# A change to a kernel

A Trainium2 kernel in raw Bass. Each change is traced through the code before it is run; then its result is given, and at the end why.

## The inputs

From the reference program:

~~~python
kernel_name = 'mk_seq_postln_d1_jaxref_r4_98ecc4'
~~~

The reference program's inputs, by name, type and shape:

~~~text
L0_attn_hidden: float32 [8, 512, 512]
L0_attn_time_decay: float32 [512]
L0_attn_time_first: float32 [512]
L0_attn_time_mix_key: float32 [1, 1, 512]
L0_attn_time_mix_value: float32 [1, 1, 512]
L0_attn_time_mix_receptance: float32 [1, 1, 512]
L0_attn_Wk: float32 [512, 512]
L0_attn_Wv: float32 [512, 512]
L0_attn_Wr: float32 [512, 512]
L0_attn_Wo: float32 [512, 512]
L0_ffn_router_w: float32 [8, 512]
L0_ffn_down_w: float32 [8, 16, 512]
L0_ffn_up_w: float32 [8, 512, 16]
~~~

## The kernel

This version passes the check below. Parts that the changes do not touch are left out, as marked.

~~~python
# ... lines 1 to 3 stand in the diff
F32 = mybir.dt.float32
F32R = mybir.dt.float32r
ALU = mybir.AluOpType
ACT = mybir.ActivationFunctionType
AX = mybir.AxisListType
NB, T, H = 8, 512, 512
C = H // 128
NT = T // 128
E, I = 8, 16
EI = E * I
HD = EI + E
U = NB * C
# ... lines 16 to 22 stand in the diff
        def sb(name, shape, dt=F32):
            return ctx.enter_context(nc.sbuf_tensor(name, shape, dt))
        def bank(name, n=1):
            return ctx.enter_context(nc.psum_tensor(name, [128, 512 * n], F32))
        def sem(name):
            return ctx.enter_context(nc.semaphore(name))
        WKH, WKL = sb("WKH", [128, C, H], F32R), sb("WKL", [128, C, H], F32R)
        WVH, WVL = sb("WVH", [128, C, H], F32R), sb("WVL", [128, C, H], F32R)
        WRH, WRL = sb("WRH", [128, C, H], F32R), sb("WRL", [128, C, H], F32R)
        WO = sb("WO", [128, C, H])
        DR = sb("DR", [128, C, HD])
        UP = sb("UP", [128, H])
# ... lines 35 to 41 stand in the diff
        KT = [sb(f"KT{i}", [128, T]) for i in range(NKT)]
        KH, KL = sb("KH", [128, C, T], F32R), sb("KL", [128, C, T], F32R)
# ... lines 44 to 53 stand in the diff
        AGT = sb("AGT", [128, T])
        GS = sb("GS", [128, 3, NT * E])
        GM = sb("GM", [128, 3, NT])
        ST, MV = sb("ST", [128, NT, 6]), sb("MV", [128, NT, 2])
# ... lines 58 to 74 stand in the diff
        spare = EX[1][:, :, :].rearrange("p a t -> p (a t)")
        def step_of(t):
# ... lines 77 to 80 left out
        class Part:
            def __init__(self, k):
# ... lines 83 to 89 stand in the diff
                self.s1, self.s2 = (x[:, i, EI * lo:EI * hi] for i in range(2))
                self.gt, self.eq = (x[:, 2, o + E * E * lo:o + E * E * hi] for o in (0, 256))
# ... lines 92 to 106 stand in the diff
            n = t % NT
            o = HD * (n % 2) + (0 if t // NT == LAST else 512 * (n // 2))
            return PARTS[step_of(t)].hidden_at[:, o:o + HD]
        def up_at(t):
            b, n = divmod(t, NT)
            if b == LAST:
                return (PX[0][:, :], PX[1][:, :], PY[:, 0:512], PY[:, 512:1024])[n]
            return PX[(n + 1) % 2][:, :]
# ... lines 115 to 122 stand in the diff
        SLOTS = range(U)
        def unit(u):
            return 0 <= u < U
        def batch(b):
            return 0 <= b < NB
        @block.sync
        def _(eng):
            def load_xt(b, c):
                if b:
                    eng.wait_ge(q["kt"], 3 * C * (b - 1) + 2 * C + c + 1)
                eng.dma_start(XT[:, c, 1:T + 1], xt[b, 128 * c:128 * c + 128, :]).then_inc(q[f"xt{c}"], 16)
# ... lines 134 to 138 left out
            def store(b, n):
                eng.wait_ge(q["nrm2"], NT * b + n + 1)
                eng.dma_start(out[b, 128 * n:128 * n + 128, :], XN[b % 2][:, n, :]).then_inc(q[f"out{n}"], 16)
            def load_w(dst, src, s):
                eng.dma_start(dst[:, :, :], src.rearrange("(c p) n -> p c n", p=128)).then_inc(q[s], 16)
            eng.dma_start(VEC[:, :, :], vec).then_inc(q["vec"], 16)
# ... lines 145 to 155 left out
            for i in range(2):
                eng.wait_ge(q["lw"], i + 2)
# ... lines 158 to 172 left out
        def _(eng):
            def whole(dst, stage, u, which):
                o = slice(128 * u, 128 * u + 128)
                eng.wait_ge(q[f"ws{which}"], 16)
                for c in range(C):
# ... lines 178 to 215 stand in the diff
                if n == 0:
# ... lines 217 to 225 stand in the diff
                for c in range(C):
                    last = eng.matmul(projected_at(t), RW[(C * b + c) % NRW][:, 128 * n:128 * n + 128], WO[:, c, :],
                                      start=(c == 0), stop=(c == C - 1))
                last.then_inc(q["wo_"], 1)
            def turn(t):
                b, n = divmod(t, NT)
                if t == 0:
                    eng.wait_ge(q["idn"], 1)
# ... lines 234 to 241 left out
                for c in range(C):
                    last = eng.transpose(x_turned_at(t)[:, 128 * c:128 * c + 128],
                                         XN[b % 2][:, n, 128 * c:128 * c + 128], IDN[:, :])
                last.then_inc(q["tr"], 1)
            def hidden(t):
# ... lines 247 to 254 left out
                for c in range(C):
                    last = eng.matmul(hidden_at(t), turned_x(b)[:, c, 128 * n:128 * n + 128], DR[:, c, :],
                                      start=(c == 0), stop=(c == C - 1))
                last.then_inc(q["h"], 1)
            def ffn_turn(k):
                p = PARTS[k]
                eng.wait_ge(q["agd"], k + 1)
                if p.b == LAST:
                    eng.wait_ge(q["res"], NT * LAST + 3 + k - LAST)
                for n in range(p.n):
                    o = slice(128 * n, 128 * n + 128)
                    last = eng.transpose(p.turned_at[:, o], p.s2[:, o], IDN[:, :])
                last.then_inc(q["agt"], 1)
# ... lines 268 to 281 left out
            eng.wait_ge(q["z0"], 1)
            for _ in range(5):
                eng.matmul(PY[:, 0:512], RW[0][:, 0:128], RW[0][:, :], start=True, stop=True)
            for s in SLOTS:
# ... lines 286 to 293 stand in the diff
                            turn(t2 + n + 2)
                        hidden(t2 + n)
                if j == 3 and one:
# ... lines 297 to 304 stand in the diff
                if j == 1 and two:
                    turn(t2)
# ... lines 307 to 316 stand in the diff
                    ffn_up(t2)
                    ffn_up(t2 + 1)
            t5, t6, t7 = (NT * (LAST - i) for i in (2, 1, 0))
# ... lines 320 to 328 left out
        def _(eng):
            eng.preload_act_table_set(TABLES)
# ... lines 331 to 383 stand in the diff
            def normalise(b, n):
                eng.wait_ge(q["nm"], 2 * b + n // 2 + 1)
                act("nrm", XN[b % 2][:, n, :], XN[b % 2][:, n, :], ACT.Identity,
                    bias=NM1[:, n:n + 1], scale=RS1[:, n:n + 1])
            def squares(b, i):
                eng.wait_ge(q["mu2"], 2 * b + i + 1)
                eng.wait_ge(q["agt"], min(b + 1, LAST))
                eng.wait_ge(q["lv2"], b)
                if b == LAST:
                    eng.wait_ge(q["sq2"], NT * b)
                for n in (2 * i, 2 * i + 1):
                    act("sq2", X1T[:, n, :], XN[b % 2][:, n, :], ACT.Square, bias=MU2[:, n:n + 1],
                        accum_out=SQ[:, n:n + 1])
            def rstd2(k):
# ... lines 398 to 404 stand in the diff
            def turned(t):
                b, n = divmod(t, NT)
                eng.wait_ge(q["tr"], t + 1)
                if n == 0:
                    if b == LAST:
                        eng.wait_ge(q["lo"], 3 * C * NB)
                    else:
                        eng.wait_ge(q["agt"], b)
                act("x1t", turned_x(b)[:, :, 128 * n:128 * n + 128],
                    x_turned_at(t).rearrange("p (c t) -> p c t", c=C), ACT.Copy)
            def ffn_copy(k):
# ... lines 416 to 419 left out
                a = p.n // 2
                act("hc", p.hs.rearrange("p (a n) h -> p a (n h)", a=a),
# ... lines 422 to 440 stand in the diff
                eng.wait_ge(q["up_"], NT * min(k, LAST))
                act("agc", p.agt, p.turned_at, ACT.Copy)
            eng.wait_ge(q["vec"], 16)
            act("etd", NTD, VEC[:, 0, :], ACT.Exp)
            for i, (stage, high) in enumerate(((X1T, WKH), (XN[0], WVH), (XN[1], WRH))):
# ... lines 446 to 449 left out
                act("hw", high[:, :, :], stage[:, :, :], ACT.Copy)
                highs(0, i)
# ... lines 452 to 494 stand in the diff
                    ffn_mid(b - 2)
# ... lines 496 to 503 stand in the diff
                          (turned, t7), (turned, t7 + 1), (ffn_mid, LAST - 1), (ffn_out, LAST - 1), (ffn_copy, LAST),
                          (rstd, LAST, 1), (normalise, LAST, 2), (ffn_in, LAST), (turned, t7 + 2), (turned, t7 + 3),
# ... lines 506 to 511 left out
        def _(eng):
            def scan_max(u):
# ... lines 514 to 572 stand in the diff
                    i = C * (2 * b + which) + c
                    if i >= 2 * C + NKT:
                        eng.wait_ge(q["lo"], C * (3 * ((i - NKT) // (2 * C))) + (i - NKT) % (2 * C) + 1)
                eng.scalar_tensor_tensor(out=full(b, which, c), in0=D[:, c, :], scalar=VEC[:, 2 + which, c:c + 1],
                                         in1=XT[:, c, 0:T], op0=ALU.mult, op1=ALU.add).then_inc(q["kt"], 1)
# ... lines 578 to 580 left out
            def residual(t):
# ... lines 582 to 585 left out
                eng.tensor_tensor(xn, xn, projected_at(t), ALU.add).then_inc(q["res"], 1)
            def stats(t):
                b, n = divmod(t, NT)
                eng.wait_ge(q["res"], t + 1)
                eng.bn_stats(ST[:, n, :], XN[b % 2][:, n, :]).then_inc(q["st"], 1)
            def moments(t):
                b, n = divmod(t, NT)
                eng.wait_ge(q["st"], t + 1)
                eng.wait_ge(q["lv"], 2 * b)
                eng.bn_aggr(MV[:, n, :], ST[:, n, :]).then_inc(q["ag"], 1)
            def offsets(b, i):
# ... lines 597 to 600 left out
                eng.scalar_tensor_tensor(out=NM1[:, o], in0=MV[:, o, 0], scalar=-1.0, in1=RS1[:, o],
                                         op0=ALU.mult, op1=ALU.mult).then_inc(q["nm"], 1)
            def residual2(t):
# ... lines 604 to 610 left out
            def mean2(b, i):
# ... lines 612 to 615 left out
            def offsets2(k):
# ... lines 617 to 624 left out
            def gate_max(k):
# ... lines 626 to 628 left out
            def gate_less(k):
                p = PARTS[k]
                eng.wait_ge(q["gm"], k + 1)
                eng.tensor_tensor(p.tiled(p.gs[0]), p.hs[:, :, EI:HD], over(p.gm[0], p.n), ALU.subtract)\
                   .then_inc(q["gd"], 1)
            def gate_top(k):
# ... lines 635 to 637 left out
                gt, eq = (g.rearrange("p (n e f) -> p n e f", n=p.n, e=E) for g in (p.gt, p.eq))
                tri = TRI[:, :].rearrange("p (e f) -> p e f", e=E).unsqueeze(1).to_broadcast([128, p.n, E, E])
                def total():
                    eng.wait_ge(q["gx"], k + 1)
                    eng.tensor_reduce(p.gm[1], p.tiled(p.gs[0]), AX.X, ALU.add).then_inc(q["gs"], 1)
                def inverse():
                    eng.wait_ge(q["gs"], k + 1)
                    eng.reciprocal(p.gm[2], p.gm[1]).then_inc(q["gr"], 1)
                def weights():
# ... lines 647 to 649 left out
                def equal():
                    eng.wait_ge(q["gw"], k + 1)
                    eng.tensor_tensor(eq, pick(2), pick(3), ALU.is_equal).then_inc(q["ge"], 1)
                def greater():
                    eng.tensor_tensor(gt, pick(2), pick(3), ALU.is_gt).then_inc(q["gt"], 1)
                def earlier():
# ... lines 656 to 658 left out
                    eng.tensor_tensor(eq, eq, tri, ALU.mult).then_inc(q["gq"], 1)
                def ahead():
                    eng.wait_ge(q["gq"], k + 1)
                    eng.wait_ge(q["gt"], k + 1)
                    eng.tensor_tensor(p.gt, p.gt, p.eq, ALU.add).then_inc(q["ga"], 1)
                def rank():
                    eng.wait_ge(q["ga"], k + 1)
                    eng.tensor_reduce(p.tiled(p.gs[2]), gt, AX.X, ALU.add).then_inc(q["gk"], 1)
                def top():
                    eng.wait_ge(q["gk"], k + 1)
# ... lines 669 to 683 stand in the diff
                eng.wait_ge(q["gg"], k + 1)
                a, o = (s.rearrange("p (n i) -> p n i", i=I) for s in (p.s1, p.s2))
                eng.tensor_tensor(o, a, p.gs[2].unsqueeze(2).to_broadcast([128, p.n * E, I]), ALU.mult)\
                   .then_inc(q["agd"], 1)
            def slot(s):
# ... lines 689 to 744 stand in the diff
            scan_max(0)
            lead(0)
            mixes(0, 2)
            def low_weights(i):
                stage, high, low = stages[i]
                eng.wait_ge(q["hw"], i + 1)
                eng.tensor_tensor(low[:, :, :], stage[:, :, :], high[:, :, :].bitcast(F32), ALU.subtract)\
                   .then_inc(q["lw"], 1)
# ... lines 753 to 758 left out
                    f(*a)
            t5, t6, t7 = (NT * (LAST - i) for i in (2, 1, 0))
# ... lines 761 to 780 stand in the diff
                f(*a)
        @block.gpsimd
        def _(eng):
            def difference(b, c):
                if b == 0 and c == 0:
                    eng.wait_ge(q["cm"], 1)
                eng.wait_ge(q[f"xt{c}"], 16 * (b + 1))
                if b == 1:
                    eng.wait_ge(q["r"], 2)
                if b:
                    eng.wait_ge(q["lo"], 3 * C * (b - 1) + 2 * C + c + 1)
                eng.tensor_tensor(D[:, c, :], XT[:, c, 1:T + 1], XT[:, c, 0:T], ALU.subtract).then_inc(q["d"], 1)
            def lows(b, which, chunks=range(C)):
                hi, lo = ((KH, KL), (VH, VL), (RH, RL))[which]
                for c in chunks:
                    i = C * (3 * b + which) + c
                    eng.wait_ge(q["hi"], i + 1)
# ... lines 798 to 813 stand in the diff
                eng.tensor_scalar(xn, xn, RS1[:, n:n + 1], NM1[:, n:n + 1], ALU.mult, ALU.add)\
                   .then_inc(q["nrp"], 1)
            def normalise2(k):
# ... lines 817 to 822 left out
            eng.memset(XT[:, :, 0:1], 0.0).then_inc(q["cm"], 1)
            eng.memset(IDN[:, :], 0.0).then_inc(q["cm"], 1)
            eng.wait_ge(q["cm"], 2)
            eng.affine_select(out=IDN[:, :], in_=IDN[:, :], compare_op=ALU.not_equal, fill=1.0, base=0,
                              pattern=[[-1, 128]], channel_multiplier=1).then_inc(q["idn"], 1)
            for c in range(C):
                difference(0, c)
            lows(0, 0)
            lows(0, 1)
# ... lines 832 to 840 stand in the diff
                if j == 1 and batch(b - 3):
# ... lines 842 to 859 stand in the diff
def kernel(L0_attn_hidden, L0_attn_time_decay, L0_attn_time_first, L0_attn_time_mix_key,
           L0_attn_time_mix_value, L0_attn_time_mix_receptance, L0_attn_Wk, L0_attn_Wv, L0_attn_Wr,
# ... lines 862 to 889 left out
~~~

## The check

Each version is built for the chip and then run in the instruction-level simulator with its race detector on. The run must end, and the outputs must be finite and agree with the reference within bounds. A version can fail by a data race, a semaphore race, a deadlock, NaN or inf, wrong values, a read of memory that it has not written, or a refusal by the build. The simulator fills memory that was never written with NaN and refuses most reads of bytes that still belong to an earlier tile. The race detector takes semaphore waits and drains, with what follows from them, as order. Queue order serves between TensorE's matmuls and transposes, except in the row-tile case below; on another engine it does not order a compute instruction's write after an earlier compute instruction's read, whatever the distance. It also counts as data races, when nothing orders them, two engines on one PSUM bank and 32-partition quadrant, reads included; two matmuls from different row tiles of one tiling mode into one bank and quadrant; and two Pool instructions in which different Q7 cores both read or both write the same 16 partitions, the cores being counted from each operand's start partition. A wait on an engine's compute instruction covers its earlier compute instructions. Most reads of SBUF or PSUM bytes last written under another tensor's name are refused, padding included.

## Change 1, to the kernel above

~~~diff
--- before.py
+++ after.py
@@ -1,3 +1,4 @@
+import math
 from contextlib import ExitStack
 import concourse.bass as bass
 from concourse import mybir
@@ -16,7 +17,12 @@
 NEG = -1e38
 EPS = 1e-5
 NKT = 3
-NRW = 7
+NRW = 9
+LEAD = 24.0
+TAIL = 60.0
+MID = 20.0
+E_TAIL = math.exp(-TAIL)
+E_BACK = math.exp(MID - TAIL)
 TABLES = "natural_log_exp_and_others"
 def rwkv_moe_postln(nc, x, xt, vec, wk, wv, wr, wo, dr, up, tri, out):
     with ExitStack() as ctx:
@@ -35,7 +41,7 @@
         IDN = sb("IDN", [128, 128])
         TRI = sb("TRI", [128, E * E])
         VEC = sb("VEC", [128, 5, C])
-        CST = sb("CST", [128, 6, C])
+        CST = sb("CST", [128, 4, C])
         XT = sb("XT", [128, C, T + 1])
         XN = [sb(f"XN{i}", [128, NT, H]) for i in range(2)]
         D = sb("D", [128, C, T])
@@ -44,10 +50,10 @@
         VH, VL = sb("VH", [128, C, T], F32R), sb("VL", [128, C, T], F32R)
         RH, RL = sb("RH", [128, C, T], F32R), sb("RL", [128, C, T], F32R)
         M = sb("M", [128, T + 1])
-        EX = [sb(f"EX{i}", [128, 4, T]) for i in range(2)]
+        EX = [sb(f"EX{i}", [128, 2, T]) for i in range(2)]
         NUM, DEN = sb("NUM", [128, T + 1]), sb("DEN", [128, T + 1])
-        TT = [sb(f"TT{i}", [128, T]) for i in range(2)]
-        NN = [sb(f"NN{i}", [128, T]) for i in range(2)]
+        NU, DQ = sb("NU", [128, T]), sb("DQ", [128, T])
+        SCR = sb("SCR", [128, C, T])
         RW = [sb(f"RW{i}", [128, T]) for i in range(NRW)]
         X1T = sb("X1T", [128, C, T])
         HS = sb("HS", [128, NT, HD])
@@ -58,17 +64,16 @@
         SUM, SQ, MU2 = sb("SUM", [128, NT]), sb("SQ", [128, NT]), sb("MU2", [128, NT])
         LV1, RS1, NM1 = sb("LV1", [128, NT]), sb("RS1", [128, NT]), sb("NM1", [128, NT])
         LV2, RS2, NM2 = sb("LV2", [128, NT]), sb("RS2", [128, NT]), sb("NM2", [128, NT])
-        PK, PR = bank("PK"), bank("PR")
-        PV = [bank("PV0"), bank("PV1")]
+        PK = [bank("PK0"), bank("PK1")]
+        PV, PR = bank("PV"), bank("PR")
         PY = bank("PY", 2)
         PX = [bank("PX0"), bank("PX1")]
-        TD, TF, NTD, CC, NCC = (CST[:, i, :] for i in range(5))
-        ONE, EPC = CST[:, 5, 0:1], CST[:, 5, 1:2]
+        TD, NTD, CC, QB = (CST[:, i, :] for i in range(4))
         def full(b, which, c):
             if which == 2:
                 return D[:, c, :]
             if b == 0:
-                return (TT + NN)[c][:, :] if which else EX[1][:, c, :]
+                return RW[1 + c][:, :] if which else SCR[:, c, :]
             return KT[(C * (2 * b + which) + c) % NKT][:, :]
         LAST = NB - 1
         STEPS = [(b, 0, NT) for b in range(LAST)] + [(LAST, 0, NT // 2), (LAST, NT // 2, NT)]
@@ -83,7 +88,7 @@
                 self.b, lo, hi = STEPS[k]
                 self.tiles, self.n = range(lo, hi), hi - lo
                 tail = self.b == LAST
-                x = EX[0] if tail else X1T
+                x = SCR if tail else X1T
                 hs = spare[:, 0:NT * HD].rearrange("p (n h) -> p n h", n=NT) if tail else HS
                 gs = spare[:, 640:736].rearrange("p (i e) -> p i e", i=3) if tail else GS
                 gm = spare[:, 768:780].rearrange("p (i n) -> p i n", i=3) if tail else GM
@@ -92,15 +97,15 @@
                 self.hs = hs[:, lo:hi, :]
                 self.gs = [gs[:, i, E * lo:E * hi] for i in range(3)]
                 self.gm = [gm[:, i, lo:hi] for i in range(3)]
-                self.agt = (TT[0] if tail else AGT)[:, 128 * lo:128 * hi]
-                self.hidden_at = (PK, PR)[lo // 2] if tail else PY
-                self.turned_at = (PV[lo // 2] if tail else PX[0])[:, 0:128 * (hi - lo)]
+                self.agt = (DQ if tail else AGT)[:, 128 * lo:128 * hi]
+                self.hidden_at = (PK[0], PR)[lo // 2] if tail else PY
+                self.turned_at = ((PV, PK[1])[lo // 2] if tail else PX[0])[:, 0:128 * (hi - lo)]
             def tiled(self, a):
                 return a.rearrange("p (n h) -> p n h", n=self.n)
         PARTS = [Part(k) for k in range(len(STEPS))]
         def projected_at(t):
             b, n = divmod(t, NT)
-            return (PK, PR, PV[0], PV[1])[n][:, :] if b == LAST else PY[:, 512 * (t % 2):512 * (t % 2) + 512]
+            return (PK[0], PR, PV, PK[1])[n][:, :] if b == LAST else PY[:, 512 * (t % 2):512 * (t % 2) + 512]
         def x_turned_at(t):
             return PY[:, 512 * (t % 2):512 * (t % 2) + 512] if t // NT == LAST else PX[t % 2][:, :]
         def hidden_at(t):
@@ -115,8 +120,8 @@
         def sems(names):
             return {n: sem("s_" + n) for n in names.split()}
         q = sems("vec ws0 ws1 ws2 wo dr up tri out0 out1 out2 out3 xt0 xt1 xt2 xt3 xn0 xn1 xn2 xn3 xm0 xm1 xm2 xm3 "
-                 "cst cm idn etd td cc hw lw z0 z1 "
-                 "d kt hi lo k v r m w rl ex1 ex2 den p dd num a bb c e ab n t g ln q f rw "
+                 "cm idn etd td cc hw lw z0 "
+                 "d kt hi lo k v r kc vc rc m w rl eb ea eq den p num bb c e rr t g ln f rw "
                  "wo_ res st ag lv rs nm nrm nrp tr x1t h hc gx gm gd gr gs gw gt ge gq ga gk gg "
                  "sa se sl sn sq sg sh agd agt agc up_ res2 mu2 sq2 lv2 rs2 nm2 nrm2")
         block = ctx.enter_context(nc.Block())
@@ -178,38 +183,37 @@
                     eng.wait_ge(q["kt"], C * which + c + 1)
                     last = eng.matmul(dst[:, :], stage[:, c, o], full(0, which, c), start=(c == 0), stop=(c == C - 1))
                 return last
-            def split(dst, weights, high, low, u, which):
+            def split(dst, weights, high, low, u, which, freed):
                 b, j = divmod(u, C)
                 o = slice(128 * j, 128 * j + 128)
                 wh, wl = weights
                 first = j == 0 if b else u == 1 + which // 2
                 if first and b == 0:
                     eng.wait_ge(q["hw"], which + 1)
-                if first:
-                    eng.wait_ge(q["hi"], C * (3 * b + which + 1))
-                for c in range(C):
-                    eng.matmul(dst[:, :], wh[:, c, o], high[:, c, :], start=(c == 0), stop=False)
-                if first and b == 0:
                     eng.wait_ge(q["lw"], which + 1)
                 for c in range(C):
+                    if first:
+                        eng.wait_ge(q["hi"], C * (3 * b + which) + c + 1)
+                    eng.matmul(dst[:, :], wh[:, c, o], high[:, c, :], start=(c == 0), stop=False)
                     eng.matmul(dst[:, :], wl[:, c, o], high[:, c, :], start=False, stop=False)
-                if first:
-                    eng.wait_ge(q["lo"], C * (3 * b + which + 1))
-                for c in range(C):
+                    if first:
+                        eng.wait_ge(q["lo"], C * (3 * b + which) + c + 1)
                     last = eng.matmul(dst[:, :], wh[:, c, o], low[:, c, :], start=False, stop=(c == C - 1))
+                    if j == C - 1 and c < C - 1:
+                        last.then_inc(q[freed], 1)
                 return last
             def key(u):
-                eng.wait_ge(q["rl"], 4 * u)
-                last = split(PK, (WKH, WKL), KH, KL, u, 0) if u else whole(PK, X1T, u, 0)
+                if u >= 2:
+                    eng.wait_ge(q["num"], u - 1)
+                last = split(PK[u % 2], (WKH, WKL), KH, KL, u, 0, "kc") if u else whole(PK[0], X1T, u, 0)
                 last.then_inc(q["k"], 1)
             def value(u):
-                if u >= 2:
-                    eng.wait_ge(q["c"], u - 1)
-                last = split(PV[u % 2], (WVH, WVL), VH, VL, u, 1) if u else whole(PV[0], XN[0], u, 1)
+                eng.wait_ge(q["c"], u)
+                last = split(PV, (WVH, WVL), VH, VL, u, 1, "vc") if u else whole(PV, XN[0], u, 1)
                 last.then_inc(q["v"], 1)
             def rec(u):
-                eng.wait_ge(q["n"], u)
-                last = split(PR, (WRH, WRL), RH, RL, u, 2) if u > 1 else whole(PR, XN[1], u, 2)
+                eng.wait_ge(q["rw"], u)
+                last = split(PR, (WRH, WRL), RH, RL, u, 2, "rc") if u > 1 else whole(PR, XN[1], u, 2)
                 last.then_inc(q["r"], 1)
             def project(t):
                 b, n = divmod(t, NT)
@@ -217,9 +221,7 @@
                     eng.wait_ge(q["rw"], C * (b + 1))
                     if b == 0:
                         eng.wait_ge(q["wo"], 16)
-                if b == LAST:
-                    eng.wait_ge(q["c"], U)
-                elif n == 0:
+                if n == 0 and b < LAST:
                     eng.wait_ge(q["hc"], b)
                 elif n >= 2:
                     eng.wait_ge(q["res"], t - 1)
@@ -286,8 +288,7 @@
                 b, j = divmod(s, C)
                 t1, t2, t3 = (NT * (b - i) for i in (1, 2, 3))
                 one, two, three = (batch(b - i) for i in (1, 2, 3))
-                if unit(s):
-                    key(s)
+                key(s)
                 if j == 2 and two:
                     for n in range(NT):
                         if n < 2:
@@ -297,8 +298,9 @@
                     project(t1 + 1)
                 if j == 1 and two:
                     project(t2 + 3)
-                if unit(s):
-                    value(s)
+                if j == 0 and two:
+                    project(t2 + 2)
+                value(s)
                 if j == 0 and three:
                     ffn_up(t3 + 2)
                     ffn_up(t3 + 3)
@@ -307,10 +309,7 @@
                     turn(t2 + 1)
                 if j == 3 and two:
                     ffn_turn(b - 2)
-                if j == 0 and two:
-                    project(t2 + 2)
-                if unit(s):
-                    rec(s)
+                rec(s)
                 if j == 2 and one:
                     project(t1)
                 if j == 3 and two:
@@ -331,53 +330,49 @@
             def act(s, *a, **k):
                 eng.activation(*a, **k).then_inc(q[s], 1)
             def decay_gates(u):
-                j, w, ex = u % C, PK[:, :], EX[u % 2]
+                j, w, ex = u % C, PK[u % 2], EX[u % 2]
                 eng.wait_ge(q["w"], u + 1)
                 if u >= 2:
-                    eng.wait_ge(q["a"], u - 1)
-                    eng.wait_ge(q["g"], u - 1)
+                    eng.wait_ge(q["num"], u - 1)
+                    eng.wait_ge(q["bb"], u - 1)
+                    eng.wait_ge(q["e"], u - 1)
                 if u == 0:
                     eng.wait_ge(q["cc"], 2)
-                act("rl", ex[:, 0, :], w, ACT.Relu, bias=NCC[:, j:j + 1])
-                act("rl", ex[:, 1, :], w, ACT.Relu, bias=CC[:, j:j + 1], scale=-1.0)
-                act("rl", ex[:, 2, :], w, ACT.Relu)
-                act("rl", ex[:, 3, :], w, ACT.Relu, scale=-1.0)
+                act("rl", ex[:, 0, :], w[:, :], ACT.Relu, scale=-1.0)
+                act("rl", ex[:, 1, :], w[:, :], ACT.Relu, bias=QB[:, j:j + 1], scale=-1.0)
+                act("rl", w[:, :], w[:, :], ACT.Relu)
             def decay_exps(u):
-                ex = EX[u % 2]
-                eng.wait_ge(q["rl"], 4 * u + 2)
-                act("ex1", ex[:, 0:2, :], ex[:, 0:2, :], ACT.Exp, scale=-1.0)
-                eng.wait_ge(q["rl"], 4 * u + 4)
-                act("ex2", ex[:, 2:4, :], ex[:, 2:4, :], ACT.Exp, scale=-1.0)
+                w, ex = PK[u % 2], EX[u % 2]
+                eng.wait_ge(q["rl"], 3 * u + 1)
+                act("eb", ex[:, 0, :], ex[:, 0, :], ACT.Exp, scale=-1.0)
+                eng.wait_ge(q["rl"], 3 * u + 3)
+                act("ea", w[:, :], w[:, :], ACT.Exp, scale=-1.0)
+                act("eq", ex[:, 1, :], ex[:, 1, :], ACT.Exp, bias=LEAD, scale=-1.0)
             def receptance(u):
                 eng.wait_ge(q["r"], u + 1)
-                if u < 2:
-                    eng.wait_ge(q["lo"], 2 * C)
-                if u >= 2:
-                    eng.wait_ge(q["q"], u - 1)
-                act("ab", TT[u % 2][:, :], PR[:, :], ACT.Abs)
-                if u >= 2:
-                    eng.wait_ge(q["rw"], u - 1)
-                act("n", NN[u % 2][:, :], PR[:, :], ACT.Relu, scale=-1.0)
-                eng.wait_ge(q["ab"], u + 1)
-                act("t", TT[u % 2][:, :], TT[u % 2][:, :], ACT.Exp, scale=-1.0)
+                act("rr", PR[:, :], PR[:, :], ACT.Relu, bias=TAIL)
+                eng.wait_ge(q["rr"], u + 1)
+                act("t", PR[:, :], PR[:, :], ACT.Exp, scale=-1.0)
             def log_g(u):
                 eng.wait_ge(q["g"], u + 1)
-                act("ln", TT[u % 2][:, :], TT[u % 2][:, :], ACT.Ln)
+                act("ln", PR[:, :], PR[:, :], ACT.Ln, scale=math.exp(MID))
             def factor(u):
-                eng.wait_ge(q["q"], u + 1)
-                act("f", NN[u % 2][:, :], NN[u % 2][:, :], ACT.Exp, scale=-1.0)
+                eng.wait_ge(q["ln"], u + 1)
+                act("f", PR[:, :], PR[:, :], ACT.Exp, scale=-1.0)
             def highs(b, which, chunks=range(C)):
-                high, free = ((KH, "k"), (VH, "v"), (RH, "r"))[which]
+                high, done, freed = ((KH, "k", "kc"), (VH, "v", "vc"), (RH, "r", "rc"))[which]
                 for c in chunks:
                     i = C * (3 * b + which) + c
                     eng.wait_ge(q["kt"], i + 1)
-                    if c == 0:
-                        eng.wait_ge(q[free], C * b)
+                    if b and c < C - 1:
+                        eng.wait_ge(q[freed], (C - 1) * (b - 1) + c + 1)
+                    elif b:
+                        eng.wait_ge(q[done], C * b)
                     act("hi", high[:, c, :], full(b, which, c), ACT.Copy)
             def rstd(b, i):
                 o = slice(2 * i, 2 * i + 2)
                 eng.wait_ge(q["ag"], NT * b + 2 * i + 2)
-                act("lv", LV1[:, o], MV[:, o, 1], ACT.Ln, bias=EPC)
+                act("lv", LV1[:, o], MV[:, o, 1], ACT.Ln, bias=EPS)
                 eng.wait_ge(q["lv"], 2 * b + i + 1)
                 eng.wait_ge(q["nrp"], NT // 2 * b)
                 act("rs", RS1[:, o], LV1[:, o], ACT.Exp, scale=-0.5)
@@ -398,7 +393,7 @@
                 p = PARTS[k]
                 o = slice(p.tiles[0], p.tiles[-1] + 1)
                 eng.wait_ge(q["sq2"], NT * p.b + p.tiles[-1] + 1)
-                act("lv2", LV2[:, o], SQ[:, o], ACT.Ln, bias=EPC, scale=1.0 / H)
+                act("lv2", LV2[:, o], SQ[:, o], ACT.Ln, bias=EPS, scale=1.0 / H)
                 eng.wait_ge(q["lv2"], k + 1)
                 eng.wait_ge(q["nrm2"], NT * p.b)
                 act("rs2", RS2[:, o], LV2[:, o], ACT.Exp, scale=-0.5)
@@ -422,19 +417,18 @@
                     p.hidden_at[:, 0:512 * a].rearrange("p (a h) -> p a h", a=a)[:, :, 0:2 * HD], ACT.Copy)
             def ffn_in(k):
                 p = PARTS[k]
-                hid = p.hs[:, :, 0:EI]
                 eng.wait_ge(q["hc"], k + 1)
-                act("sa", p.tiled(p.s1), hid, ACT.Abs)
-                act("sn", p.tiled(p.s2), hid, ACT.Relu, scale=-1.0)
+                act("sa", p.tiled(p.s1), p.hs[:, :, 0:EI], ACT.Relu, bias=TAIL)
+                eng.wait_ge(q["gd"], k + 1)
+                act("gx", p.gs[0], p.gs[0], ACT.Exp)
                 eng.wait_ge(q["sa"], k + 1)
                 act("se", p.s1, p.s1, ACT.Exp, scale=-1.0)
-                eng.wait_ge(q["gd"], k + 1)
-                act("gx", p.gs[0], p.gs[0], ACT.Exp)
+            def ffn_mid(k):
+                p = PARTS[k]
                 eng.wait_ge(q["se"], k + 1)
-                act("sl", p.s1, p.s1, ACT.Ln, bias=ONE)
-            def ffn_mid(k):
-                eng.wait_ge(q["sq"], k + 1)
-                act("sg", PARTS[k].s1, PARTS[k].s1, ACT.Exp, scale=-1.0)
+                act("sl", p.s1, p.s1, ACT.Ln, bias=E_BACK, scale=math.exp(MID))
+                eng.wait_ge(q["sl"], k + 1)
+                act("sg", p.s1, p.s1, ACT.Exp, scale=-1.0)
             def ffn_out(k):
                 p = PARTS[k]
                 eng.wait_ge(q["agt"], k + 1)
@@ -452,43 +446,41 @@
             for s in SLOTS:
                 b, j = divmod(s, C)
                 one, two, three = (batch(b - i) for i in (1, 2, 3))
-                if unit(s - 2):
-                    log_g(s - 2)
+                t2 = NT * (b - 2)
+                if unit(s - 1):
+                    log_g(s - 1)
+                    factor(s - 1)
                 if j == 2 and two:
-                    turned(NT * (b - 2) + 2)
-                    turned(NT * (b - 2) + 3)
+                    turned(t2 + 2)
+                    turned(t2 + 3)
                 if j == 1 and three:
                     rstd2(b - 3)
-                if j == 1 and two:
-                    rstd(b - 2, 0)
-                if unit(s - 1):
-                    receptance(s - 1)
-                if j == 1 and two:
-                    normalise(b - 2, 0)
-                if unit(s - 2):
-                    factor(s - 2)
-                if j == 0 and b and batch(b):
+                if j == 0 and b:
                     highs(b, 2)
                 if j == 2 and two:
                     ffn_copy(b - 2)
                 if j == 3 and batch(b + 1):
                     highs(b + 1, 0, range(3))
-                if s and unit(s):
+                if s:
                     decay_gates(s)
+                    decay_exps(s)
+                if j == 1 and two:
+                    rstd(b - 2, 0)
+                receptance(s)
+                if j == 1 and two:
+                    normalise(b - 2, 0)
                 if j == 2 and two:
                     ffn_in(b - 2)
                 if j == 3 and batch(b + 1):
                     highs(b + 1, 0, range(3, C))
                 if j == 3 and two:
                     ffn_out(b - 2)
-                if s and unit(s):
-                    decay_exps(s)
                 if j == 0 and three:
                     squares(b - 3, 0)
                     squares(b - 3, 1)
                 if j == 1 and two:
-                    turned(NT * (b - 2))
-                    turned(NT * (b - 2) + 1)
+                    turned(t2)
+                    turned(t2 + 1)
                     rstd(b - 2, 1)
                     normalise(b - 2, 2)
                 if j == 2 and two:
@@ -496,8 +488,8 @@
                 if j == 3 and batch(b + 1):
                     highs(b + 1, 1)
             t6, t7 = NT * (LAST - 1), NT * LAST
-            for f, *a in ((log_g, U - 2), (receptance, U - 1), (factor, U - 2), (squares, LAST - 2, 0),
-                          (log_g, U - 1), (rstd, LAST - 1, 0), (factor, U - 1), (squares, LAST - 2, 1),
+            for f, *a in ((log_g, U - 1), (factor, U - 1), (squares, LAST - 2, 0),
+                          (rstd, LAST - 1, 0), (squares, LAST - 2, 1),
                           (rstd2, LAST - 2), (normalise, LAST - 1, 0), (turned, t6), (turned, t6 + 1),
                           (rstd, LAST - 1, 1), (normalise, LAST - 1, 2), (turned, t6 + 2), (turned, t6 + 3),
                           (rstd, LAST, 0), (ffn_copy, LAST - 1), (ffn_in, LAST - 1), (normalise, LAST, 0),
@@ -514,59 +506,53 @@
                 j = u % C
                 eng.wait_ge(q["k"], u + 1)
                 eng.wait_ge(q["w"], u)
-                eng.tensor_tensor_scan(M[:, 1:T + 1], TD[:, j:j + 1].to_broadcast([128, T]), PK[:, :], NEG,
+                eng.tensor_tensor_scan(M[:, 1:T + 1], TD[:, j:j + 1].to_broadcast([128, T]), PK[u % 2][:, :], NEG,
                                        ALU.add, ALU.max).then_inc(q["m"], 1)
             def lead(u):
-                j = u % C
+                j, pk = u % C, PK[u % 2]
                 eng.wait_ge(q["m"], u + 1)
-                eng.scalar_tensor_tensor(out=PK[:, :], in0=PK[:, :], scalar=VEC[:, 1, j:j + 1],
+                eng.scalar_tensor_tensor(out=pk[:, :], in0=pk[:, :], scalar=NTD[:, j:j + 1],
                                          in1=M[:, 0:T], op0=ALU.add, op1=ALU.subtract).then_inc(q["w"], 1)
             def scan_den(u):
-                ex = EX[u % 2]
-                eng.wait_ge(q["ex1"], u + 1)
+                eng.wait_ge(q["eb"], u + 1)
+                eng.wait_ge(q["ea"], u + 1)
                 eng.wait_ge(q["e"], u)
-                eng.tensor_tensor_scan(DEN[:, 1:T + 1], ex[:, 0, :], ex[:, 1, :], 0.0, ALU.mult, ALU.add)\
+                eng.tensor_tensor_scan(DEN[:, 1:T + 1], PK[u % 2][:, :], EX[u % 2][:, 0, :], 0.0, ALU.mult, ALU.add)\
                    .then_inc(q["den"], 1)
             def value_kept(u):
-                ex = EX[u % 2]
+                b = EX[u % 2][:, 0, :]
                 eng.wait_ge(q["v"], u + 1)
                 eng.wait_ge(q["den"], u + 1)
-                eng.tensor_tensor(ex[:, 1, :], ex[:, 1, :], PV[u % 2][:, :], ALU.mult).then_inc(q["p"], 1)
+                eng.tensor_tensor(b, b, PV[:, :], ALU.mult).then_inc(q["p"], 1)
             def value_now(u):
-                pv = PV[u % 2]
-                eng.wait_ge(q["ex2"], u + 1)
-                eng.tensor_tensor(pv[:, :], EX[u % 2][:, 3, :], pv[:, :], ALU.mult).then_inc(q["bb"], 1)
-            def past_den(u):
-                eng.wait_ge(q["den"], u + 1)
-                eng.wait_ge(q["ex2"], u + 1)
-                eng.tensor_tensor(DEN[:, 0:T], EX[u % 2][:, 2, :], DEN[:, 0:T], ALU.mult).then_inc(q["dd"], 1)
+                eng.wait_ge(q["eq"], u + 1)
+                eng.wait_ge(q["p"], u + 1)
+                eng.tensor_tensor(PV[:, :], EX[u % 2][:, 1, :], PV[:, :], ALU.mult).then_inc(q["bb"], 1)
             def scan_num(u):
-                ex = EX[u % 2]
+                eng.wait_ge(q["p"], u + 1)
+                eng.wait_ge(q["c"], u)
+                eng.tensor_tensor_scan(NUM[:, 1:T + 1], PK[u % 2][:, :], EX[u % 2][:, 0, :], 0.0, ALU.mult, ALU.add)\
+                   .then_inc(q["num"], 1)
+            def numerator(u):
+                eng.wait_ge(q["num"], u + 1)
+                eng.wait_ge(q["bb"], u + 1)
                 eng.wait_ge(q["rw"], u)
-                eng.memset(NUM[:, 0:1], 0.0).then_inc(q["z1"], 1)
-                eng.wait_ge(q["p"], u + 1)
-                eng.tensor_tensor_scan(NUM[:, 1:T + 1], ex[:, 0, :], ex[:, 1, :], 0.0, ALU.mult, ALU.add)\
-                   .then_inc(q["num"], 1)
-            def past_num(u):
-                eng.wait_ge(q["num"], u + 1)
-                eng.wait_ge(q["z1"], u + 1)
-                eng.tensor_tensor(NUM[:, 0:T], EX[u % 2][:, 2, :], NUM[:, 0:T], ALU.mult).then_inc(q["a"], 1)
-            def numerator(u):
-                eng.wait_ge(q["a"], u + 1)
-                eng.wait_ge(q["bb"], u + 1)
-                eng.tensor_tensor(NUM[:, 0:T], NUM[:, 0:T], PV[u % 2][:, :], ALU.add).then_inc(q["c"], 1)
+                eng.tensor_tensor(NU[:, :], NUM[:, 0:T], PV[:, :], ALU.add).then_inc(q["c"], 1)
             def gate(u):
                 eng.wait_ge(q["e"], u + 1)
                 eng.wait_ge(q["t"], u + 1)
-                eng.scalar_tensor_tensor(out=TT[u % 2][:, :], in0=TT[u % 2][:, :], scalar=1.0, in1=EX[u % 2][:, 3, :],
+                eng.scalar_tensor_tensor(out=PR[:, :], in0=PR[:, :], scalar=E_TAIL, in1=DQ[:, :],
                                          op0=ALU.add, op1=ALU.mult).then_inc(q["g"], 1)
             def weigh(u):
                 b, j = divmod(u, C)
                 eng.wait_ge(q["f"], u + 1)
                 eng.wait_ge(q["c"], u + 1)
+                if u == 0:
+                    eng.wait_ge(q["lo"], 2 * C)
                 if u >= NRW:
                     eng.wait_ge(q["wo_"], NT * ((u - NRW) // C + 1))
-                eng.tensor_tensor(RW[u % NRW][:, :], NUM[:, 0:T], NN[u % 2][:, :], ALU.mult).then_inc(q["rw"], 1)
+                eng.scalar_tensor_tensor(out=RW[u % NRW][:, :], in0=NU[:, :], scalar=E_BACK, in1=PR[:, :],
+                                         op0=ALU.mult, op1=ALU.mult).then_inc(q["rw"], 1)
             def mix(b, which, c):
                 eng.wait_ge(q["d"], C * b + c + 1)
                 if which < 2:
@@ -669,15 +655,11 @@
                     eng.scalar_tensor_tensor(out=p.gs[2], in0=p.gs[2], scalar=2.0, in1=p.gs[1],
                                              op0=ALU.is_lt, op1=ALU.mult).then_inc(q["gg"], 1)
                 return [(f,) for f in (total, inverse, weights, equal, greater, earlier, ahead, rank, top)]
-            def silu_log(k):
-                p = PARTS[k]
-                eng.wait_ge(q["sl"], k + 1)
-                eng.wait_ge(q["sn"], k + 1)
-                eng.tensor_tensor(p.s1, p.s1, p.s2, ALU.add).then_inc(q["sq"], 1)
             def silu(k):
                 p = PARTS[k]
                 eng.wait_ge(q["sg"], k + 1)
-                eng.tensor_tensor(p.tiled(p.s1), p.tiled(p.s1), p.hs[:, :, 0:EI], ALU.mult).then_inc(q["sh"], 1)
+                eng.scalar_tensor_tensor(out=p.tiled(p.s1), in0=p.tiled(p.s1), scalar=E_BACK, in1=p.hs[:, :, 0:EI],
+                                         op0=ALU.mult, op1=ALU.mult).then_inc(q["sh"], 1)
             def silu_gate(k):
                 p = PARTS[k]
                 eng.wait_ge(q["sh"], k + 1)
@@ -689,56 +671,42 @@
                 b, j = divmod(s, C)
                 t1, t2, t3 = (NT * (b - i) for i in (1, 2, 3))
                 top, two, three = batch(b - 1), batch(b - 2), batch(b - 3)
-                def now(*fs):
-                    return [(f, s) for f in fs if s and unit(s)]
-                def past(*fs):
-                    return [(f, s - 1) for f in fs if unit(s - 1)]
                 def when(ok, *steps):
                     return list(steps) if ok else []
                 def mixed(a, which, *cs):
                     return [(mix, a, which, c) for c in cs if a and batch(a)]
-                weight = [(weigh, s - 2)] if unit(s - 2) else []
+                head = [(scan_max, s), (lead, s)] if s else []
+                weight = [(weigh, s - 1)] if s else []
+                body = [(scan_den, s), (value_kept, s), (scan_num, s), (value_now, s), (numerator, s)]
+                last = [(gate, s)]
                 if j == 0:
-                    return (when(three, (residual2, t3), (residual2, t3 + 1), (mean2, b - 3, 0))
-                            + past(scan_den) + mixed(b, 2, 0) + now(scan_max, lead)
-                            + mixed(b, 2, 1) + past(value_kept) + mixed(b, 2, 2) + past(past_den, value_now)
-                            + mixed(b, 2, 3) + weight + past(scan_num) + when(two, (residual, t2 + 1)) + past(past_num)
-                            + when(three, (residual2, t3 + 2)) + past(numerator)
-                            + when(three, (residual2, t3 + 3)) + past(gate)
-                            + when(three, (mean2, b - 3, 1)))
+                    return (mixed(b, 2, 0, 1) + head + weight + mixed(b, 2, 2, 3)
+                            + when(three, (residual2, t3), (residual2, t3 + 1), (mean2, b - 3, 0)) + body
+                            + when(two, (residual, t2 + 1)) + last
+                            + when(three, (residual2, t3 + 2), (residual2, t3 + 3), (mean2, b - 3, 1)))
                 if j == 1:
-                    return (when(two, (stats, t2), (stats, t2 + 1), (moments, t2), (moments, t2 + 1)) + past(scan_den)
-                            + when(two, (residual, t2 + 2), (offsets, b - 2, 0)) + now(scan_max, lead)
-                            + when(two, (stats, t2 + 2)) + past(value_kept) + when(three, (offsets2, b - 3))
-                            + past(past_den, value_now) + when(two, (residual, t2 + 3)) + weight + past(scan_num)
-                            + when(two, (stats, t2 + 3)) + past(past_num)
-                            + when(two, (moments, t2 + 2), (moments, t2 + 3)) + past(numerator)
-                            + when(two, (offsets, b - 2, 1)) + past(gate))
+                    return (head + weight + when(two, (stats, t2), (stats, t2 + 1), (moments, t2), (moments, t2 + 1),
+                                                 (residual, t2 + 2)) + body
+                            + when(two, (offsets, b - 2, 0), (stats, t2 + 2)) + when(three, (offsets2, b - 3))
+                            + when(two, (residual, t2 + 3), (stats, t2 + 3), (moments, t2 + 2), (moments, t2 + 3)) + last
+                            + when(two, (offsets, b - 2, 1)))
                 if j == 2:
                     gates = gate_top(b - 2) if two else []
-                    big = past(scan_num, past_num, numerator, gate) + mixed(b + 1, 0, 0, 1, 2)
-                    body = []
-                    for n in range(max(len(gates), len(big))):
-                        body += big[n:n + 1] + gates[n:n + 1]
-                    return (past(scan_den, value_kept) + now(scan_max, lead) + past(past_den, value_now) + weight
-                            + when(two, (gate_max, b - 2), (gate_less, b - 2)) + body
-                            + when(two, (silu_log, b - 2), (silu, b - 2), (silu_gate, b - 2)))
-                return (past(scan_den) + now(scan_max, lead) + past(value_kept) + when(top, (residual, t1))
-                        + past(past_den) + mixed(b + 1, 0, 3) + past(value_now) + mixed(b + 1, 1, 0) + weight
-                        + past(scan_num) + mixed(b + 1, 1, 1) + past(past_num) + mixed(b + 1, 1, 2) + past(numerator)
-                        + mixed(b + 1, 1, 3) + past(gate))
+                    return (head + weight + mixed(b + 1, 0, 0, 1, 2) + when(two, (gate_max, b - 2), (gate_less, b - 2))
+                            + body + gates + last + when(two, (silu, b - 2), (silu_gate, b - 2)))
+                return (head + weight + when(top, (residual, t1)) + mixed(b + 1, 0, 3) + mixed(b + 1, 1, 0, 1) + body
+                        + mixed(b + 1, 1, 2) + last + mixed(b + 1, 1, 3))
             eng.memset(RW[0][:, :], 0.0).then_inc(q["z0"], 1)
             eng.memset(M[:, 0:1], NEG).then_inc(q["z0"], 1)
             eng.memset(DEN[:, 0:1], 0.0).then_inc(q["z0"], 1)
-            eng.memset(ONE, 1.0).then_inc(q["z0"], 1)
-            eng.memset(EPC, EPS).then_inc(q["z0"], 1)
-            eng.wait_ge(q["z0"], 5)
+            eng.memset(NUM[:, 0:1], 0.0).then_inc(q["z0"], 1)
+            eng.wait_ge(q["z0"], 4)
             eng.wait_ge(q["etd"], 1)
             eng.tensor_scalar(TD, NTD, -1.0, None, ALU.mult).then_inc(q["td"], 1)
             eng.wait_ge(q["td"], 1)
             eng.tensor_tensor(CC, TD, VEC[:, 1, :], ALU.add).then_inc(q["cc"], 1)
             eng.wait_ge(q["cc"], 1)
-            eng.tensor_scalar(NCC, CC, -1.0, None, ALU.mult).then_inc(q["cc"], 1)
+            eng.tensor_scalar(QB, CC, -1.0, LEAD, ALU.mult, ALU.add).then_inc(q["cc"], 1)
             stages = ((X1T, WKH, WKL), (XN[0], WVH, WVL), (XN[1], WRH, WRL))
             mixes(0, 0)
             mixes(0, 1)
@@ -761,20 +729,19 @@
             def gating(k):
                 return [(gate_max, k), (gate_less, k)] + gate_top(k)
             g6, g7, g8 = gating(LAST - 1), gating(LAST), gating(LAST + 1)
-            for f, *a in ([(scan_den, U - 1), (value_kept, U - 1), (past_den, U - 1), (value_now, U - 1), (weigh, U - 2),
-                           (scan_num, U - 1), (residual2, t5), (residual, t6 + 1), (past_num, U - 1),
-                           (residual2, t5 + 1), (mean2, LAST - 2, 0), (numerator, U - 1), (gate, U - 1),
+            for f, *a in ([(residual2, t5), (weigh, U - 1), (residual, t6 + 1),
+                           (residual2, t5 + 1), (mean2, LAST - 2, 0),
                            (stats, t6), (stats, t6 + 1), (moments, t6), (moments, t6 + 1), (residual2, t5 + 2),
                            (residual2, t5 + 3), (mean2, LAST - 2, 1), (residual, t6 + 2), (offsets, LAST - 1, 0),
-                           (stats, t6 + 2), (weigh, U - 1), (offsets2, LAST - 2), (residual, t6 + 3),
+                           (stats, t6 + 2), (offsets2, LAST - 2), (residual, t6 + 3),
                            (stats, t6 + 3), (moments, t6 + 2), (moments, t6 + 3), (offsets, LAST - 1, 1),
                            (residual, t7), (stats, t7), (residual, t7 + 1), (stats, t7 + 1), (moments, t7),
-                           (moments, t7 + 1)] + [(offsets, LAST, 0)] + g6[:6] + [(silu_log, LAST - 1)] + g6[6:]
+                           (moments, t7 + 1)] + [(offsets, LAST, 0)] + g6
                           + [(residual, t7 + 2), (silu, LAST - 1), (silu_gate, LAST - 1), (stats, t7 + 2),
                              (residual, t7 + 3), (stats, t7 + 3), (moments, t7 + 2), (moments, t7 + 3), (offsets, LAST, 1)] + g7[:2]
                           + [(residual2, t6), (residual2, t6 + 1), (mean2, LAST - 1, 0)] + g7[2:6]
-                          + [(silu_log, LAST)] + g7[6:] + [(silu, LAST), (silu_gate, LAST)] + g8[:2]
-                          + [(residual2, t6 + 2), (residual2, t6 + 3), (mean2, LAST - 1, 1)] + g8[2:6] + [(silu_log, LAST + 1)] + g8[6:]
+                          + g7[6:] + [(silu, LAST), (silu_gate, LAST)] + g8[:2]
+                          + [(residual2, t6 + 2), (residual2, t6 + 3), (mean2, LAST - 1, 1)] + g8[2:]
                           + [(silu, LAST + 1), (silu_gate, LAST + 1), (offsets2, LAST - 1), (residual2, t7),
                              (residual2, t7 + 1), (mean2, LAST, 0), (residual2, t7 + 2), (residual2, t7 + 3),
                              (mean2, LAST, 1), (offsets2, LAST), (offsets2, LAST + 1)]):
@@ -798,16 +765,10 @@
                     eng.tensor_tensor(lo[:, c, :], full(b, which, c), hi[:, c, :].bitcast(F32), ALU.subtract)\
                        .then_inc(q["lo"], 1)
             def denominator(u):
-                eng.wait_ge(q["dd"], u + 1)
-                eng.wait_ge(q["ex2"], u + 1)
-                eng.wait_ge(q["bb"], u + 1)
-                e2 = EX[u % 2][:, 3, :]
-                eng.tensor_tensor(e2, DEN[:, 0:T], e2, ALU.add).then_inc(q["e"], 1)
-            def exponent(u):
-                eng.wait_ge(q["ln"], u + 1)
-                eng.wait_ge(q["n"], u + 1)
-                eng.tensor_tensor(NN[u % 2][:, :], TT[u % 2][:, :], NN[u % 2][:, :], ALU.add)\
-                   .then_inc(q["q"], 1)
+                eng.wait_ge(q["den"], u + 1)
+                eng.wait_ge(q["eq"], u + 1)
+                eng.wait_ge(q["g"], u)
+                eng.tensor_tensor(DQ[:, :], DEN[:, 0:T], EX[u % 2][:, 1, :], ALU.add).then_inc(q["e"], 1)
             def normalise(b, n):
                 xn = XN[b % 2][:, n, :]
                 eng.wait_ge(q["nm"], 2 * b + n // 2 + 1)
@@ -832,9 +793,7 @@
             lows(0, 2, range(1))
             for s in SLOTS:
                 b, j = divmod(s, C)
-                if unit(s - 2):
-                    exponent(s - 2)
-                if j == 0 and b and batch(b):
+                if j == 0 and b:
                     lows(b, 2)
                 if j == 1 and batch(b - 2):
                     normalise(b - 2, 1)
@@ -842,18 +801,20 @@
                     normalise2(b - 3)
                 if j == 3 and batch(b + 1):
                     lows(b + 1, 0)
-                if unit(s - 1):
-                    denominator(s - 1)
-                if s == 1:
+                if j == 2 and batch(b + 1):
+                    difference(b + 1, 2)
+                    difference(b + 1, 3)
+                denominator(s)
+                if s == 0:
                     lows(0, 2, range(1, C))
                 if j == 1 and batch(b - 2):
                     normalise(b - 2, 3)
-                if j in (1, 2) and batch(b + 1):
-                    difference(b + 1, 2 * j - 2)
-                    difference(b + 1, 2 * j - 1)
+                if j == 1 and batch(b + 1):
+                    difference(b + 1, 0)
+                    difference(b + 1, 1)
                 if j == 3 and batch(b + 1):
                     lows(b + 1, 1)
-            for f, *a in ((exponent, U - 2), (denominator, U - 1), (exponent, U - 1), (normalise2, LAST - 2),
+            for f, *a in ((normalise2, LAST - 2),
                           (normalise, LAST - 1, 1), (normalise, LAST - 1, 3), (normalise, LAST, 1),
                           (normalise, LAST, 3), (normalise2, LAST - 1), (normalise2, LAST), (normalise2, LAST + 1)):
                 f(*a)
~~~

### Trace

1. The diff in order.
- Constants: `NRW` 7 to 9; `LEAD`, `TAIL`, `MID`, `E_TAIL`, `E_BACK`.
- SBUF: `CST` 6 to 4 rows; `EX` four planes to two; `TT`, `NN` out; `NU`, `DQ`, `SCR` in.
- PSUM: `PK` becomes two banks, `PV` one; tail parts and projections are renamed to match.
- Semaphores: `kc vc rc eb ea eq rr` in; `z1 ex1 ex2 dd a ab n q sq sn td`-style names change or go.
- TensorE: `split` interleaves per chunk; the waits of `key`, `value`, `rec`, `project` change; `project(t2 + 2)` moves ahead of `value(s)`.
- ScalarE: new decay, receptance, log and silu formulas; `receptance(s)` replaces `receptance(s - 1)`; float biases.
- VectorE: the body of a unit runs in its own slot; the gate works in PSUM.
- Pool: `exponent` goes, `denominator(s)` writes `DQ`, differences move.

2. Space. EX loses 8192 bytes per partition, TT and NN lose 8192; NU and DQ add 4096, SCR 8192, RW 4096; CST loses 32. The net is 32 bytes fewer. PSUM is PK0, PK1, PV, PR, PY (2), PX0, PX1, which is 8 banks. `spare` now has 1024 elements; its users end at 544, 736 and 780. All fit.

3. Arithmetic. `lead` gives w = k - TD - M. The decay is exp(-relu(w)) and the kept weight exp(-relu(-w)). The current weight is exp(24 - relu(24 - CC - w)) = exp(min(24, w + CC)). At the first column M is -1e38, so the decay is 0 and the lead is e^24, finite. The gate holds e^-60(1 + e^-r)·DQ; Ln with scale e^20 and Exp give e^40/(...); `E_BACK` = e^-40 undoes it. Silu cancels likewise. No wrong value appears.

4. Operands. Are two PSUM inputs ever given to VectorE? `scan_den` takes PK and EX, `value_now` EX and PV, `gate` PR and DQ, `weigh` NU and PR: one each. Pool's `denominator` reads DEN and EX and writes DQ, all SBUF. The Trainium skill (ScalarE: Activation LUTs) allows immediate scale and bias, so `bias=TAIL` is legal for the instruction; the builder's handling is not printed.

5. Chunk reuse. At the last unit of a batch `last.then_inc(q[freed], 1)` fires for c = 0, 1, 2 after the low product. For b = 1, c = 0, `highs` waits for `kc` 1; c = 3 waits for `k` 4. For b = 7, c = 2 the wait is 21, and seven batches give 21 by then. Pool writes the low half only after `hi`, so this is closed.

6. RW as staging. `full(0, 1, c)` is RW[1] to RW[4]. `weigh(0)` waits for `lo` 2C, and `value_kept(0)` has waited for `v` 1, so `weigh(1)` on the same queue comes after the readers. Closed.

7. Does ScalarE overwrite PK safely? `act("rl", ex[:, 0, :], w[:, :], ...)` and the QB line read the bank, then `act("rl", w[:, :], w[:, :], ACT.Relu)` writes it, with no `rl` wait between. Under the stated order rule this write after earlier reads on ScalarE is exposed. The version before has a like pair in slot 1: `value_kept(0)` reads PV0 and `value_now(0)` writes it, waiting only for `ex2`, and it passed. That does not prove this one safe, so a data race stays possible.

8. Projection. For the last batch, `project` with n >= 2 now also waits for `res`; whether that suits the tail order lies in left-out lines. For n = 0, `rw` 32 covers every earlier reader of PK, PV and PR.

9. Slot order, early trips. In slot 0 `receptance(0)` waits for `r` 1 from `rec(0)`. In slot 1 `rec(1)` waits for `rw` 1; `weigh(0)` needs `f`, which ScalarE issues first in slot 1. In slot 3 ScalarE's fourth high chunk follows `receptance(3)`, whose `rec(3)` needs only `weigh(2)`. These progress.

10. Slot 9: b = 2, j = 1, `two` true, t2 = 0. The TensorE queue is `key(9)`, `project(3)`, `value(9)`, `turn(0)`, `turn(1)`, `rec(9)`; the context line `turn(t2 + 1)` stands above `rec(s)`. ScalarE's queue is `log_g(8)`, `factor(8)`, `decay_gates(9)`, `decay_exps(9)`, `rstd(0, 0)`, `receptance(9)`, `normalise(0, 0)`, `turned(0)`.

11. Can these two queues both move? `receptance(9)` begins with `eng.wait_ge(q["r"], u + 1)`, so it needs `r` 10, which is `rec(9)`. TensorE reaches `rec(9)` only after `turn(0)`. `turn(0)` transposes `XN[b % 2][:, n, ...]`, tile 0 of batch 0, which `normalise(0, 0)` overwrites in place: `act("nrm", XN[b % 2][:, n, :], ...)`.

12. The waits of `turn` are partly left out (lines 234 to 241). Its data must be the normalised tile: `turned` copies it as the input of `hidden`, and tile 0 is normalised only by ScalarE, Pool taking tiles 1 and 3. A `turn(0)` that did not wait for that write would race with it, and the earlier kernel passed with `normalise` and `turn` in this same slot. So `turn(0)` waits for `nrm`.

13. Could another engine supply `nrm`? Only ScalarE's `normalise` increments it; Pool's version increments `nrp`. Could `normalise(0, 0)` go ahead of `receptance(9)`? The Trainium skill (PSUM page) states that ScalarE's queue is strict FIFO. So `normalise(0, 0)` is behind `receptance(9)`, which is behind `rec(9)`, behind `turn(0)`, behind `normalise(0, 0)`: a cycle.

14. Why was it absent before? The old slot ran `receptance(s - 1)`, here `receptance(8)`, which needs `r` 9 from the previous slot's `rec(8)`. ScalarE then reached `normalise(0, 0)`, and TensorE went on. Moving receptance to the present unit left `turn` in front of `rec(s)`.

15. The rest of slot 9: VectorE's `offsets(0, 0)` comes after the body and before `gate(9)`. The body needs `v` 10, from `value(9)`, issued before `turn(0)`, so `nm` arrives. That does not break the cycle.

16. Weighing: the cycle of step 13 closes on every schedule at the first slot where `two` holds with j = 1. The unguarded in-place Relu of step 7 comes earlier but is only a possible finding. An unseen builder objection to float biases is less likely still. The forecast is a hang in slot 9.

Verdict before the run: it deadlocks (chance of passing: 6 in 100).

### Result

The version deadlocked.

~~~text
DeadlockException: Deadlock detected!
simulate(): machine quiescent with 45 timeline(s) still parked — deadlock:
  core 0 I-101: parked on SemWait { wait: SyncWait { sync_type: semaphore, id: 133, ant_name: Some("s_kt"), wait_mode: sem_ge_imm, wait_value: Some(45), wait_reg: None }, receive_overhead_ns: 0 }
  core 0 I-2635: parked on SemWait { wait: SyncWait { sync_type: semaphore, id: 138, ant_name: Some("s_r"), wait_mode: sem_ge_imm, wait_value: Some(10), wait_reg: None }, receive_overhead_ns: 8 }
  core 0 I-4127: parked on SemWait { wait: SyncWait { sync_type: semaphore, id: 155, ant_name: Some("s_t"), wait_mode: sem_ge_imm, wait_value: Some(10), wait_reg: None }, receive_overhead_ns: 7 }
  core 0 I-5774: parked on SemWait { wait: SyncWait { sync_type: semaphore, id: 166, ant_name: Some("s_nm"), wait_mode: sem_ge_imm, wait_value: Some(2), wait_reg: None }, receive_overhead_ns: 35 }
  core 0 I-721: parked on SemWait { wait: SyncWait { sync_type: semaphore, id: 167, ant_name: Some("s_nrm"), wait_mode: sem_ge_imm, wait_value: Some(1), wait_reg: None }, receive_overhead_ns: 29 }
[cut]
~~~

## Trying a fix

Steps 10 to 14 already found this: `s_r` 10 is `receptance(9)`, `s_nrm` 1 is `turn(0)`, and `s_t` 10 is `gate(9)`. `s_nm` 2 is Pool's `normalise(0, 3)`, behind that gate; `s_kt` 45 is `load_xt(4, 0)`. Issuing `rec(s)` before both turns breaks the ring.

~~~diff
--- before.py
+++ after.py
@@ -305,10 +305,10 @@
                     ffn_up(t3 + 2)
                     ffn_up(t3 + 3)
+                if j == 3 and two:
+                    ffn_turn(b - 2)
+                rec(s)
                 if j == 1 and two:
                     turn(t2)
                     turn(t2 + 1)
-                if j == 3 and two:
-                    ffn_turn(b - 2)
-                rec(s)
                 if j == 2 and one:
                     project(t1)
~~~

`rec(9)` then waits only for `rw` 9, which `weigh(8)` supplies, so `receptance(9)`, `normalise(0, 0)` and `turn(0)` follow in that order. No wait, count or byte changes. Later slots show no ring in the printed lines. Two risks remain: the in-place Relu of `decay_gates` may count as a race, and the last projections now wait for `res`, in a tail order that is left out. A pass is somewhat more likely than not. Chance of passing: 62 in 100.

The patched version passed the check.

The run confirms that issuing `rec(s)` ahead of the two turns removes the ring, and it raised no race on the Relu of `decay_gates`; the patched version was not run on a chip. The patch cures the fault. It gives up only the place of `turn(t2)` and `turn(t2 + 1)` ahead of `rec(s)`. ScalarE's queue is another place to mend: `normalise(b - 2, 0)` could stand before `receptance(s)`; that order was not run.

## Why change 1 failed

The rule, from the code and the Trainium skill: ScalarE's queue is strict FIFO and matmuls start in program order, so a wait whose producer stands behind it in a loop of queues is never met.

A chip would hang too, because the waits cannot be satisfied; not run.

The trace in hindsight. Step 13 decided it, resting on the queues of step 10. Step 12 inferred the `nrm` wait, whose line is left out; the message confirms such a wait.

Step 1 is false: it lists `td` among names that "change or go", but the new list still has `td`, and it is still waited on. `sn` and `sq` stay in the list too, on a line that the diff does not change, though no printed line of the new version uses them.

Step 7 left the in-place Relu on PK open. The patched version keeps those lines, and its run raised no race; for the chip that settles nothing. That pass also settles the doubt over float biases in step 16, and the hidden tail order of step 8 as far as the check goes.

To carry over. When a change moves a consumer on one in-order queue, or makes it wait for a later producer, check on the producing queue what stands ahead of that producer, and whether any of it waits, directly or through other queues, for work behind the consumer.
